# Cross-attention with relative bias, expert-choice routing, routed and shared expert layers

A Trainium2 kernel in raw Bass, and a series of changes to it. Each change is traced through the code, then its result is given.

The kernel runs phases in turn: attention over 128 batches, routing of tokens to 16 experts, the routed expert feed-forward, and a shared expert that also adds the routed outputs back. In each long phase the sync queue moves tiles between DRAM and two-slot SBUF buffers, the tensor engine writes PSUM, and the scalar, vector and Pool engines evacuate and combine. Every engine walks the same sequence of steps: a few peeled with Python integers, a `Fori` loop with symbolic indices that handles two slots per trip, and a peeled tail. Counting semaphores order the engines; those raised in the steps are awaited at thresholds computed from the step number. `wait` skips a threshold that is a Python integer of zero or less, and `at_least` and `below` return True for symbolic indices.

## The inputs

The reference program's inputs, by name, type and shape:

~~~text
x: float32 [128, 128, 256]
ctx_1024: float32 [128, 128, 256]
L0_xattn_Wq: float32 [256, 256]
L0_xattn_bq: float32 [256]
L0_xattn_Wk: float32 [256, 256]
L0_xattn_bk: float32 [256]
L0_xattn_Wv: float32 [256, 256]
L0_xattn_bv: float32 [256]
L0_xattn_rel_emb: float32 [16, 249]
L0_ffn_gate_w: float32 [16, 256]
L0_ffn_Wg: float32 [16, 512, 256]
L0_ffn_Wu: float32 [16, 512, 256]
L0_ffn_Wd: float32 [16, 256, 512]
L0_ffn_Ws_g: float32 [512, 256]
L0_ffn_Ws_u: float32 [512, 256]
L0_ffn_Ws_d: float32 [256, 512]
~~~

## The kernel

This version passes the check below. Parts that the changes do not touch are left out, as marked.

~~~python
import concourse.bass as bass
from concourse import mybir
from contextlib import ExitStack
B, S, D = 128, 128, 256
H = 16
DK = D // H
E = 16
F = 512
CAP = S * 2 // E
P = 128
DC = D // P
FC = F // P
G = 4
GH = H // G
VW = DK + 1
EPS = 1e-5
LOWEST = -3.0e38
MAXLEN = 125
RELS = 2 * S - 1
fp32 = mybir.dt.float32
f32r = mybir.dt.float32r
u32 = mybir.dt.uint32
ALU = mybir.AluOpType
ACT = mybir.ActivationFunctionType
AX = mybir.AxisListType
def head_of(group, j):
    return (j // 2) * (H // 2) + 2 * group + j % 2
def wait(eng, sem, n):
    if not (isinstance(n, int) and n <= 0):
        eng.wait_ge(sem, n)
def count(eng, n):
    if not isinstance(n, int):
        eng.compute_val(n)
    return n
def batches(eng, body):
    for b in range(4):
        body(b, b % 2)
    with eng.Fori(2, B // 2 - 1) as i:
        for s in range(2):
            body(2 * i + s, s)
    for b in range(B - 2, B):
        body(b, b % 2)
def at_least(b, n):
    return not isinstance(b, int) or b >= n
def below(b, n):
    return not isinstance(b, int) or b < n
def attention_phase(nc, sem, x, ctx_in, wq, wk, wv, bq, bk, bv, rel, gate, x1_d, xn_d, lg_d):
    with ExitStack() as ctx:
        def sb(name, shape, dt=fp32):
            return ctx.enter_context(nc.sbuf_tensor(name, shape, dt))
        def pb(name, shape):
            return ctx.enter_context(nc.psum_tensor(name, shape, fp32))
        ident = sb("a_ident", [P, P])
        flip = sb("flip", [P, P])
        wq_s = sb("wq_s", [P, DC, D])
        wk_s = sb("wk_s", [P, DC, D])
# ... lines 57 to 60 left out
        bv_row = sb("bv_row", [1, D])
        bv_all = sb("bv_all", [P, D])
        bias_in = sb("bias_in", [P, H, S])
        nbias = sb("nbias", [P, G, GH, S])
# ... lines 65 to 113 left out
        v_done = sem("v_done")
        q_done = sem("q_done")
        kT_done = sem("kT_done")
        v1_done = sem("v1_done")
# ... lines 118 to 138 left out
        def rounds(b, s):
            return b // 2 + 1 if isinstance(b, int) else (b - s) // 2 + 1
        block = ctx.enter_context(nc.Block())
        @block.sync
        def _(sp):
# ... lines 144 to 146 left out
            sp.dma_start(gate_s[:, :, :], gate.rearrange("(c p) n -> p c n", p=P)).then_inc(const_ld, 16)
            with nc.allow_non_contiguous_dma(reason="a bias vector is spread over the partitions once"):
                sp.dma_start(bq_s[:, :], bq.rearrange("(c p) -> p c", p=P)).then_inc(const_ld, 16)
                sp.dma_start(bk_s[:, :], bk.rearrange("(c p) -> p c", p=P)).then_inc(const_ld, 16)
# ... lines 151 to 165 left out
            load_x(2, 0)
            def store_rows(b, s):
                sp.wait_ge(x1_done, b + 1)
                sp.dma_start(x1_d[b], x1[s][:, :]).then_inc(x1_st[s], 16)
                sp.wait_ge(x2_done, b + 1)
                sp.dma_start(xn_d[b], x2[s][:, :]).then_inc(x2_st[s], 16)
            def store_logits(b, s):
                sp.wait_ge(lg_done, b + 1)
                sp.dma_start(lg_d[b], lg[s][:, :]).then_inc(lg_st[s], 16)
            def body(b, s):
                if below(b, B - 3):
                    load_x(b + 3, 1 - s)
                if below(b, B - 2):
                    load_ctx(b + 2, s)
                if at_least(b, 1):
                    store_rows(b - 1, 1 - s)
                if at_least(b, 2):
                    store_logits(b - 2, s)
            for b in range(4):
                body(b, b % 2)
            with sp.Fori(2, B // 2 - 2) as i:
                for s in range(2):
                    body(2 * i + s, s)
            for b in range(B - 4, B):
                body(b, b % 2)
            store_rows(B - 1, 1)
            store_logits(B - 2, 0)
            store_logits(B - 1, 1)
            for s in range(2):
                for done in (x1_st[s], x2_st[s], lg_st[s]):
                    sp.wait_ge(done, 16 * B // 2)
        @block.gpsimd
        def _(pool):
            pool.memset(ident[:, :], 0.0).then_inc(ident0, 1)
            pool.memset(flip[:, :], 0.0).then_inc(ident0, 1)
            pool.memset(parity[:, :], 0.0).then_inc(par0, 1)
            pool.memset(ppow[:, :], -0.5)
            pool.memset(epsc[:, :], EPS)
            pool.wait_ge(ident0, 2)
            pool.affine_select(out=flip[:, :], in_=flip[:, :], compare_op=ALU.not_equal, fill=-1.0,
                               base=1 - P, pattern=[[1, P]], channel_multiplier=1).then_inc(flip_made, 1)
            pool.affine_select(out=ident[:, :], in_=ident[:, :], compare_op=ALU.not_equal, fill=1.0,
                               base=0, pattern=[[-1, P]], channel_multiplier=1).then_inc(const_pool, 1)
            pool.wait_ge(const_ld, 16 * (7 + H))
            pool.partition_broadcast(bv_all[:, :], bv_row[0:1, :], channels=P).then_inc(const_pool, 1)
            pool.wait_ge(const_pool, 2)
            def keep_residual(b, s):
                pool.wait_ge(x_ld[s], 16 * rounds(b, s))
                wait(pool, x1_done, b - 1)
                pool.tensor_tensor(xb[s][:, :], xt[s][:, :], bv_all[:, :], ALU.add).then_inc(xb_done, 1)
            def inverse_root(b, s, stats, mv, rs, eps, rstd):
                pool.wait_ge(stats, b + 1)
                pool.tensor_tensor(rs[s][:, 1:2], mv[s][:, 1:2], epsc[:, :], ALU.add).then_inc(eps, 1)
                pool.wait_ge(eps, b + 1)
                pool.tensor_tensor(rs[s][:, 0:1], rs[s][:, 1:2], ppow[:, :], ALU.pow).then_inc(rstd, 1)
            keep_residual(0, 0)
            inverse_root(0, 0, stats1, mv1, rs1, eps1, rstd1)
            keep_residual(1, 1)
            inverse_root(1, 1, stats1, mv1, rs1, eps1, rstd1)
            def second_norm(b, s):
                inverse_root(b, s, stats2, mv2, rs2, eps2, rstd2)
                ready, used, stored = count(pool, b + 1), count(pool, b - 1), count(pool, 16 * (rounds(b, s) - 1))
                pool.wait_ge(const_pool, 2)
                pool.wait_ge(rstd2, ready)
                wait(pool, x2t_done, used)
                wait(pool, x2_st[s], stored)
                pool.tensor_scalar(x2[s][:, :], x1[s][:, :], mv2[s][:, 0:1], rs2[s][:, 0:1],
                                   ALU.subtract, ALU.mult).then_inc(x2_done, 1)
            def body(b, s):
                if at_least(b, 1):
                    second_norm(b - 1, 1 - s)
                if below(b, B - 2):
                    inverse_root(b + 2, s, stats1, mv1, rs1, eps1, rstd1)
                pool.wait_ge(att_done, b + 1)
                if at_least(b, 2):
                    pool.wait_ge(x1_st[s], 16 * (rounds(b, s) - 1))
                pool.tensor_tensor(x1[s][:, :], att[s][:, :], xb[s][:, :], ALU.add).then_inc(x1_done, 1)
                if below(b, B - 2):
                    keep_residual(b + 2, s)
            batches(pool, body)
            second_norm(B - 1, 1)
        @block.tensor
        def _(pe):
            pe.wait_ge(const_ld, 16 * (7 + H))
            pe.wait_ge(const_pool, 1)
            pe.wait_ge(flip_made, 1)
            for g in range(G):
                for j in range(GH):
                    last = pe.matmul(s_ps[g][:, j, :], flip[:, :], bias_in[:, head_of(g, j), :], start=True, stop=True)
            last.then_inc(flipped, 1)
            def transposes(b, s):
                pe.wait_ge(xn_done, b + 1)
                pe.wait_ge(c_ld[s], 16 * rounds(b, s))
                wait(pe, q_done, 4 * b)
                wait(pe, kT_done, b)
                for c in range(DC):
# ... lines 262 to 265 left out
            def project_qk(b, s):
                pe.wait_ge(xcT_done, b + 1)
                for w, o in ((wq_s, 0), (wk_s, DC)):
                    for m in range(DC):
                        for c in range(DC):
                            last = pe.matmul(front[:, o + m, :], w[:, c, m * P:(m + 1) * P], xcT[s][:, o + c, :],
                                             start=c == 0, stop=c == DC - 1)
                last.then_inc(qk_done, 1)
            def project_v(b, s):
                wait(pe, lg_done, b - 2)
# ... lines 276 to 280 left out
            def scores(b, s):
                if isinstance(b, int) and b == 0:
                    pe.wait_ge(const_dve, 6)
                wait(pe, max_done, H * b)
                pe.wait_ge(q_done, 4 * (b + 1))
                pe.wait_ge(kT_done, b + 1)
                for j in range(GH):
# ... lines 288 to 292 left out
            def probs_T(b, s, g):
# ... lines 294 to 296 left out
                elif g == 2:
                    if below(b, B - 1):
                        pe.wait_ge(v1_done, b + 2)
                    if at_least(b, 3):
                        pe.wait_ge(x2T_done, b - 2)
                elif g == 3:
                    pe.wait_ge(pT_done, 4 * b + 2)
                else:
                    wait(pe, pT_done, 4 * b)
                bank = ring[1] if g == 2 else ring[0]
                for j in range(GH):
                    last = pe.transpose(bank[:, j, :], pr[s][:, g, j, :], ident[:, :])
# ... lines 309 to 319 left out
            def rows_T(b, s):
                pe.wait_ge(x2_done, b + 1)
                pe.wait_ge(pT_done, 4 * b + 7 if not isinstance(b, int) or b < B - 1 else 4 * B)
                for c in range(DC):
                    last = pe.transpose(ring[1][:, c, :], x2[s][:, c * P:(c + 1) * P], ident[:, :])
# ... lines 325 to 335 left out
            def body(b, s):
                if below(b, B - 1):
                    transposes(b + 1, 1 - s)
                if at_least(b, 2):
                    logits(b - 2, s)
                probs_T(b, s, 0)
                if below(b, B - 1):
                    project_qk(b + 1, 1 - s)
                    project_v(b + 1, 1 - s)
                probs_T(b, s, 1)
                weigh_values(b, s, 0)
                probs_T(b, s, 2)
                weigh_values(b, s, 1)
                probs_T(b, s, 3)
                if below(b, B - 1):
                    scores(b + 1, 1 - s)
                weigh_values(b, s, 2)
                weigh_values(b, s, 3)
                if at_least(b, 1):
                    rows_T(b - 1, 1 - s)
            batches(pe, body)
            logits(B - 2, 0)
            pe.wait_ge(lg_done, B - 1)
            rows_T(B - 1, 1)
            logits(B - 1, 1)
        @block.scalar
        def _(act):
            def front_T(b, s):
                act.wait_ge(t_done, b + 1)
                wait(act, v_done, b - 1)
                act.activation(xcT[s][:, :, :], front[:, :, :], ACT.Copy).then_inc(xcT_done, 1)
            def keys(b, s):
                act.wait_ge(q_done, 4 * (b + 1))
                wait(act, s_done, b - 1)
                for c in range(DC):
                    last = act.activation(kT[s][:, c, :], front[:, DC + c, :], ACT.Identity, bias=bk_s[:, c:c + 1])
                last.then_inc(kT_done, 1)
            def values(b, s):
                act.wait_ge(v_done, b + 1)
                wait(act, av_done, b - 1)
                act.activation(v1[s][:, :, 0:DK],
                               ring[1][:, 0:2, :].rearrange("p a (h d) -> p (a h) d", d=DK),
                               ACT.Copy).then_inc(v1_done, 1)
            def exps(b, s, g):
                wait(act, pt_done, 4 * (b - 2) + g + 1)
                for j in range(GH):
                    act.wait_ge(max_done, H * b + GH * g + j + 1)
                    act.activation(pr[s][:, g, j, :], sc[s][:, g, j, :], ACT.Exp,
                                   bias=nmax[s][:, g, j:j + 1], scale=-1.0).then_inc(exp_done, 1)
            def rows(b, s):
                act.wait_ge(x2t_done, b + 1)
# ... lines 387 to 398 left out
            def body(b, s):
                if below(b, B - 1):
                    front_T(b + 1, 1 - s)
                if at_least(b, 2):
                    logits(b - 2, s)
                exps(b, s, 0)
                if below(b, B - 1):
                    keys(b + 1, 1 - s)
                exps(b, s, 1)
                if below(b, B - 1):
                    values(b + 1, 1 - s)
                exps(b, s, 2)
                exps(b, s, 3)
                if at_least(b, 1):
                    rows(b - 1, 1 - s)
# ... lines 414 to 418 left out
        def _(dve):
# ... lines 420 to 434 left out
            def stats(src, b, s, st, mv, var, done):
                dve.bn_stats(st[s][:, :], src[s][:, :]).then_inc(var, 1)
                ready = count(dve, b + 1)
                dve.wait_ge(const_dve, 6)
                dve.wait_ge(var, ready)
                dve.bn_aggr(mv[s][:, :], st[s][:, :]).then_inc(done, 1)
            def stats_in(b, s):
# ... lines 442 to 449 left out
            def queries(b, s):
                dve.wait_ge(qk_done, b + 1)
                wait(dve, s_done, b - 1)
                for c in range(DC):
                    for j in range(2):
                        dve.tensor_scalar(qm[s][:, c, j, :], front[:, c, :], bq_s[:, c:c + 1], parity[:, j:j + 1],
                                          ALU.add, ALU.mult).then_inc(q_done, 1)
            def add_bias_and_max(b, s, g):
                ready, used = count(dve, b + 1), count(dve, H * (b - 2) + GH * (g + 1))
                dve.wait_ge(const_dve, 6)
                if g == 0:
                    dve.wait_ge(s_done, ready)
                wait(dve, exp_done, used)
                for j in range(GH):
                    dve.tensor_tensor_reduce(out=sc[s][:, g, j, :], in0=s_ps[g][:, j, :], in1=nbias[:, g, j, :],
# ... lines 465 to 488 left out
            def body(b, s):
                add_bias_and_max(b, s, 0)
                if at_least(b, 1):
                    stats_out(b - 1, 1 - s)
                add_bias_and_max(b, s, 1)
                add_bias_and_max(b, s, 2)
                probs_out(b, s, 0)
                add_bias_and_max(b, s, 3)
                if below(b, B - 1):
                    queries(b + 1, 1 - s)
                probs_out(b, s, 1)
                if below(b, B - 2):
                    stats_in(b + 2, s)
                probs_out(b, s, 2)
                if below(b, B - 2):
                    norm_in(b + 2, s)
                probs_out(b, s, 3)
                normalise(b, s)
            batches(dve, body)
            stats_out(B - 1, 1)
def routing_phase(nc, sem, lg_d, gidx, wts, idx_col):
    HALF = E * CAP // P
    with ExitStack() as ctx:
        def sb(name, shape, dt=fp32):
            return ctx.enter_context(nc.sbuf_tensor(name, shape, dt))
# ... lines 514 to 525 left out
        idx_ps = ctx.enter_context(nc.psum_tensor("r_idx_ps", [P, HALF, P], fp32))
# ... lines 527 to 536 left out
        def _(sp):
            sp.dma_start(raw[:, :, :], lg_d[:, :, :]).then_inc(lg_ld, 16)
        @block.gpsimd
        def _(pool):
            pool.memset(ident[:, :], 0.0).then_inc(zeroed, 1)
            pool.iota(first_row[:, :], pattern=[[0, 1]], base=0, channel_multiplier=S).then_inc(rows_made, 1)
            pool.wait_ge(zeroed, 1)
            pool.affine_select(out=ident[:, :], in_=ident[:, :], compare_op=ALU.not_equal, fill=1.0,
                               base=0, pattern=[[-1, P]], channel_multiplier=1).then_inc(ident_made, 1)
        @block.scalar
        def _(act):
            act.wait_ge(step, 2)
            act.activation(ex[:, :, :], rest[:, :, :], ACT.Exp).then_inc(exp_done, 1)
        @block.tensor
        def _(pe):
            pe.wait_ge(ident_made, 1)
            pe.wait_ge(places, 1)
            for half in range(HALF):
                last = pe.transpose(idx_ps[:, half, :], place_f[:, half * P:(half + 1) * P], ident[:, :])
            last.then_inc(turned, 1)
        @block.vector
        def _(dve):
            def over_experts(t):
                return t[:, :, :].rearrange("p e t -> p t e")
            def per_token(t):
                return t[:, :].rearrange("p (o t) -> p o t", o=1).to_broadcast([P, E, S])
            dve.wait_ge(lg_ld, 16)
            dve.tensor_reduce(top[:, :], over_experts(raw), AX.X, ALU.max).then_inc(step, 1)
            dve.wait_ge(step, 1)
            dve.tensor_tensor(rest[:, :, :], raw[:, :, :], per_token(top), ALU.subtract).then_inc(step, 1)
            dve.wait_ge(exp_done, 1)
            dve.tensor_reduce(tot[:, :], over_experts(ex), AX.X, ALU.add).then_inc(step, 1)
            dve.wait_ge(step, 3)
            dve.reciprocal(inv[:, :], tot[:, :]).then_inc(step, 1)
            dve.wait_ge(step, 4)
            dve.tensor_tensor(score[:, :, :], ex[:, :, :], per_token(inv), ALU.mult).then_inc(step, 1)
            dve.wait_ge(step, 5)
            for e in range(E):
                dve.max(wts[:, e, 0:8], score[:, e, :]).then_inc(step, 1)
            dve.wait_ge(step, 5 + E)
            for e in range(E):
                dve.max_index(place[:, e, 0:8], wts[:, e, 0:8], score[:, e, :]).then_inc(step, 1)
            for e in range(E):
                dve.match_replace(rest[:, e, :], wts[:, e, 0:8], score[:, e, :], -1.0).then_inc(step, 1)
            dve.wait_ge(step, 5 + 3 * E)
            for e in range(E):
                dve.max(wts[:, e, 8:16], rest[:, e, :]).then_inc(step, 1)
            dve.wait_ge(step, 5 + 4 * E)
            for e in range(E):
                dve.max_index(place[:, e, 8:16], wts[:, e, 8:16], rest[:, e, :]).then_inc(step, 1)
            dve.wait_ge(rows_made, 1)
            dve.wait_ge(step, 5 + 5 * E)
            dve.tensor_copy(place_f[:, :], place[:, :, :].rearrange("p e r -> p (e r)")).then_inc(places, 1)
            dve.tensor_copy(first_row_f[:, :], first_row[:, :]).then_inc(places, 1)
            dve.wait_ge(places, 2)
            dve.tensor_scalar(gidx[:, :], place_f[:, :], first_row_f[:, :], None, ALU.add)
            dve.wait_ge(turned, 1)
            dve.tensor_copy(idx_col[:, :, :], idx_ps[:, :, :])
def expert_phase(nc, sem, xn_rows, wg, wu, wd, gidx, wts, eo_d):
    Q = 4
    R = CAP // Q
    N = R * P
    with ExitStack() as ctx:
        def sb(name, shape, dt=fp32):
            return ctx.enter_context(nc.sbuf_tensor(name, shape, dt))
        def pb(name, shape):
            return ctx.enter_context(nc.psum_tensor(name, shape, fp32))
        ident = sb("e_ident", [P, P])
        raw = [sb(f"e_raw{k}", [P, DC * F]) for k in range(3)]
        whi = [[sb(f"e_whi{k}{s}", [P, DC * F], f32r) for s in range(2)] for k in range(3)]
        wlo = [[sb(f"e_wlo{k}{s}", [P, DC * F], f32r) for s in range(2)] for k in range(3)]
# ... lines 608 to 621 left out
        ident0 = sem("e_ident0")
        ident_made = sem("e_ident_made")
        w_ld = [sem(f"e_w_ld{k}") for k in range(3)]
        whi_done = sem("e_whi_done")
        wlo_done = sem("e_wlo_done")
        idx_done = sem("e_idx_done")
        we_done = sem("e_we_done")
        xg_ld = [sem(f"e_xg_ld{s}") for s in range(2)]
        xt_done = sem("e_xt_done")
        xhi_done = sem("e_xhi_done")
        xlo_done = sem("e_xlo_done")
# ... lines 633 to 640 left out
        y_st = [sem(f"e_y_st{s}") for s in range(2)]
        block = ctx.enter_context(nc.Block())
        w_src = [wg, wu, wd]
        def steps(eng, body):
            for e in range(2):
                for q in range(Q):
                    body(e, e % 2, q)
            with eng.Fori(1, E // 2 - 1) as i:
                for es in range(2):
                    for q in range(Q):
                        body(2 * i + es, es, q)
            for e in range(E - 2, E):
                for q in range(Q):
                    body(e, e % 2, q)
        def rounds(n, s):
            return n // 2 + 1 if isinstance(n, int) else (n - s) // 2 + 1
        @block.sync
        def _(sp):
            def load_weight(e, k):
                wait(sp, wlo_done, 3 * e + k - 2)
                sp.dma_start(raw[k][:, :].rearrange("p (c n) -> p c n", c=D // P if k < 2 else F // P),
                             w_src[k][e].rearrange("(c p) n -> p c n", p=P)).then_inc(w_ld[k], 16)
            for e in range(2):
                for k in range(3):
                    load_weight(e, k)
            def body(e, es, q):
                n = Q * e + q
                sp.wait_ge(ya_done, n + 1)
                sp.wait_ge(yb_done, n + 1)
                sp.dma_start(eo_d[:, e, q * R:(q + 1) * R, :], yo[q % 2][:, :, :]).then_inc(y_st[q % 2], 16)
                if q > 0 and below(e, E - 2):
                    load_weight(e + 2, q - 1)
            steps(sp, body)
            for s in range(2):
                sp.wait_ge(y_st[s], 16 * E * Q // 2)
        @block.gpsimd
        def _(pool):
            pool.memset(ident[:, :], 0.0).then_inc(ident0, 1)
            pool.wait_ge(ident0, 1)
            pool.affine_select(out=ident[:, :], in_=ident[:, :], compare_op=ALU.not_equal, fill=1.0,
                               base=0, pattern=[[-1, P]], channel_multiplier=1).then_inc(ident_made, 1)
            def indices(e, es):
                if at_least(e, 2):
                    for s in range(2):
                        pool.wait_ge(xg_ld[s], 16 * R * (Q // 2) * (e - 1))
                pool.tensor_copy(idx_e[es][:, :], gidx[:, bass.ds(e * CAP, CAP)]).then_inc(idx_done, 1)
            def gather(n, e, es, q):
                ready, used = count(pool, e + 1), count(pool, n - 1)
                pool.wait_ge(ident_made, 1)
                if q == 0:
                    pool.wait_ge(idx_done, ready)
                wait(pool, xt_done, used)
                for r in range(R):
                    pool.indirect_dma_start(
                        out=xg[q % 2][:, r, :], out_offset=None, in_=xn_rows,
                        in_offset=bass.IndirectOffsetOnAxis(ap=idx_e[es][:, q * R + r:q * R + r + 1], axis=0),
                    ).then_inc(xg_ld[q % 2], 16)
            indices(0, 0)
            gather(0, 0, 0, 0)
            gather(1, 0, 0, 1)
            def body(e, es, q):
                n = Q * e + q
                if q == 1 and below(e, E - 1):
                    indices(e + 1, 1 - es)
                if q < Q - 2:
                    gather(n + 2, e, es, q + 2)
                elif below(e, E - 1):
                    gather(n + 2, e + 1, 1 - es, q + 2 - Q)
                for f in range(FC):
                    ready, used = count(pool, FC * n + f + 1), count(pool, n - 1)
                    pool.wait_ge(hhi_done, ready)
                    if f == 0:
                        wait(pool, y_done, used)
                    pool.tensor_tensor(hlo[q % 2][:, f, :], hid[f % 2][:, :], hhi[q % 2][:, f, :].bitcast(fp32),
                                       ALU.subtract).then_inc(hlo_done, 1)
            steps(pool, body)
        @block.tensor
        def _(pe):
            pe.wait_ge(ident_made, 1)
            def slots_T(n, q):
                pe.wait_ge(xg_ld[q % 2], 16 * R * rounds(n, q % 2))
                wait(pe, xlo_done, n)
                for r in range(R):
                    for c in range(DC):
                        last = pe.transpose(x_ps[:, c, r * P:(r + 1) * P], xg[q % 2][:, r, c * P:(c + 1) * P],
                                            ident[:, :])
                last.then_inc(xt_done, 1)
            def up(n, e, es, q, f):
                if f == 0:
                    pe.wait_ge(xlo_done, n + 1)
                    pe.wait_ge(xhi_done, n + 1)
                    if q == 0:
                        pe.wait_ge(wlo_done, 3 * (e + 1))
                wait(pe, hid_done, FC * n + f - 1)
                for k, bank in ((0, g_ps[f % 2]), (1, u_ps[f % 2])):
# ... lines 736 to 753 left out
            def body(e, es, q):
                n = Q * e + q
                up(n, e, es, q, 0)
                if q > 0:
                    down(n - 1, es, q - 1)
                elif at_least(e, 1):
                    down(n - 1, 1 - es, Q - 1)
                up(n, e, es, q, 1)
                if below(e, E - 1) or q < Q - 1:
                    slots_T(n + 1, (q + 1) % Q)
                up(n, e, es, q, 2)
                up(n, e, es, q, 3)
# ... lines 766 to 768 left out
        def _(act):
            def slots_hi(n, q):
                act.wait_ge(xt_done, n + 1)
                wait(act, gu_done, FC * (n - 1))
                act.activation(xhi[q % 2][:, :, :], x_ps[:, :, :], ACT.Copy).then_inc(xhi_done, 1)
            def out_half(n, e, es, q):
                act.wait_ge(y_done, n + 1)
                if at_least(n, 2):
                    act.wait_ge(y_st[q % 2], 16 * (rounds(n, q % 2) - 1))
                act.wait_ge(we_done, e + 1)
                for r in range(R // 2):
                    last = act.activation(yo[q % 2][:, r, :], y_ps[:, r, :], ACT.Copy,
                                          scale=w_e[es][:, q * R + r:q * R + r + 1])
                last.then_inc(ya_done, 1)
            slots_hi(0, 0)
            def hidden(n, q, f):
                act.wait_ge(gu_done, FC * n + f + 1)
                wait(act, hid_done, FC * n + f - 1)
                act.activation(act_g[f % 2][:, :], g_ps[f % 2][:, :], ACT.Gelu).then_inc(gelu_done, 1)
            def hidden_hi(n, q, f):
                act.wait_ge(hid_done, FC * n + f + 1)
                if f == 0:
                    wait(act, y_done, n - 1)
                act.activation(hhi[q % 2][:, f, :], hid[f % 2][:, :], ACT.Copy).then_inc(hhi_done, 1)
            def body(e, es, q):
                n = Q * e + q
                hidden(n, q, 0)
                hidden_hi(n, q, 0)
                if q > 0:
                    out_half(n - 1, e, es, q - 1)
                elif at_least(e, 1):
                    out_half(n - 1, e - 1, 1 - es, Q - 1)
                hidden(n, q, 1)
                hidden_hi(n, q, 1)
                if below(e, E - 1) or q < Q - 1:
                    slots_hi(n + 1, (q + 1) % Q)
                hidden(n, q, 2)
                hidden_hi(n, q, 2)
                hidden(n, q, 3)
                hidden_hi(n, q, 3)
            steps(act, body)
            out_half(E * Q - 1, E - 1, 1, Q - 1)
        @block.vector
        def _(dve):
            def weight_parts(e, es, k):
                dve.wait_ge(w_ld[k], 16 * (e + 1))
                wait(dve, y_done, Q * (e - 1))
                dve.tensor_copy(whi[k][es][:, :], raw[k][:, :]).then_inc(whi_done, 1)
                dve.wait_ge(whi_done, 3 * e + k + 1)
                dve.tensor_tensor(wlo[k][es][:, :], raw[k][:, :], whi[k][es][:, :].bitcast(fp32),
                                  ALU.subtract).then_inc(wlo_done, 1)
            def shares(e, es):
                wait(dve, ya_done, Q * (e - 1))
# ... lines 822 to 844 left out
            def body(e, es, q):
                n = Q * e + q
                product(n, q, 0)
                if q > 0:
                    out_half(n - 1, e, es, q - 1)
                elif at_least(e, 1):
                    out_half(n - 1, e - 1, 1 - es, Q - 1)
                product(n, q, 1)
                if below(e, E - 1) or q < Q - 1:
                    slots_lo(n + 1, (q + 1) % Q)
                product(n, q, 2)
                product(n, q, 3)
                if below(e, E - 1):
                    if q == 0:
                        shares(e + 1, 1 - es)
                    else:
                        weight_parts(e + 1, 1 - es, q - 1)
            steps(dve, body)
            out_half(E * Q - 1, E - 1, 1, Q - 1)
def shared_phase(nc, sem, xn_d, x1_d, sg, su, sd, idx_col, eo_d, out):
    Q = 4
    N = Q * S
    STEPS = B // Q
    HALF = E * CAP // P
    with ExitStack() as ctx:
        def sb(name, shape, dt=fp32):
            return ctx.enter_context(nc.sbuf_tensor(name, shape, dt))
        def pb(name, shape):
            return ctx.enter_context(nc.psum_tensor(name, shape, fp32))
        ident = sb("s_ident", [P, P])
        tok_i = sb("s_tok_i", [P, S], u32)
        tok = sb("s_tok", [P, S])
        raw = [sb(f"s_raw{k}", [P, DC * F]) for k in range(3)]
        whi = [sb(f"s_whi{k}", [P, DC * F], f32r) for k in range(3)]
        wlo = [sb(f"s_wlo{k}", [P, DC * F], f32r) for k in range(3)]
# ... lines 880 to 894 left out
        ident0 = sem("s_ident0")
        ident_made = sem("s_ident_made")
        tok_made = sem("s_tok_made")
        tok_done = sem("s_tok_done")
        w_ld = [sem(f"s_w_ld{k}") for k in range(3)]
        whi_done = sem("s_whi_done")
        wlo_done = sem("s_wlo_done")
        x_ld = [sem(f"s_x_ld{s}") for s in range(2)]
        r_ld = [sem(f"s_r_ld{s}") for s in range(2)]
        eo_ld = [sem(f"s_eo_ld{s}") for s in range(2)]
        xt_done = sem("s_xt_done")
        xhi_done = sem("s_xhi_done")
        xlo_done = sem("s_xlo_done")
        hot_done = sem("s_hot_done")
        gu_done = sem("s_gu_done")
        gelu_done = sem("s_gelu_done")
        hid_done = sem("s_hid_done")
        hhi_done = sem("s_hhi_done")
        hlo_done = sem("s_hlo_done")
        y_done = sem("s_y_done")
        o_done = sem("s_o_done")
        o_st = [sem(f"s_o_st{s}") for s in range(2)]
        block = ctx.enter_context(nc.Block())
        def steps(eng, body):
            for n in range(4):
                body(n, n % 2)
            with eng.Fori(2, STEPS // 2 - 1) as i:
                for s in range(2):
                    body(2 * i + s, s)
            for n in range(STEPS - 2, STEPS):
                body(n, n % 2)
        def rounds(n, s):
            return n // 2 + 1 if isinstance(n, int) else (n - s) // 2 + 1
        eo_v = eo_d.rearrange("b (h e) r d -> (e r) h b d", h=HALF)
        @block.sync
        def _(sp):
            def load(n, s):
                rows = bass.ds(n * Q, Q)
                wait(sp, xt_done, n - 1)
                sp.dma_start(xg[s][:, :, :], xn_d[rows].rearrange("b t d -> t b d")).then_inc(x_ld[s], 16)
                wait(sp, y_done, n - 1)
                for half in range(HALF):
                    sp.dma_start(eo[s][:, half, :, :], eo_v[:, half, rows, :]).then_inc(eo_ld[s], 16)
                wait(sp, o_done, n - 1)
                sp.dma_start(res[s][:, :, :], x1_d[rows].rearrange("b t d -> t b d")).then_inc(r_ld[s], 16)
            for k, w in enumerate((sg, su, sd)):
                sp.dma_start(raw[k][:, :].rearrange("p (c n) -> p c n", c=D // P if k < 2 else F // P),
                             w.rearrange("(c p) n -> p c n", p=P)).then_inc(w_ld[k], 16)
            load(0, 0)
            load(1, 1)
            def body(n, s):
                sp.wait_ge(o_done, n + 1)
                sp.dma_start(out[bass.ds(n * Q, Q)].rearrange("b t d -> t b d"), yo[s][:, :, :]).then_inc(o_st[s], 16)
                if below(n, STEPS - 2):
                    load(n + 2, s)
            steps(sp, body)
            for s in range(2):
                sp.wait_ge(o_st[s], 16 * STEPS // 2)
        @block.gpsimd
        def _(pool):
            pool.memset(ident[:, :], 0.0).then_inc(ident0, 1)
            pool.iota(tok_i[:, :], pattern=[[1, S]], base=0, channel_multiplier=0).then_inc(tok_made, 1)
            pool.wait_ge(ident0, 1)
            pool.affine_select(out=ident[:, :], in_=ident[:, :], compare_op=ALU.not_equal, fill=1.0,
                               base=0, pattern=[[-1, P]], channel_multiplier=1).then_inc(ident_made, 1)
            def body(n, s):
                for f in range(FC):
                    ready, used = count(pool, FC * n + f + 1), count(pool, n - 1)
                    pool.wait_ge(hhi_done, ready)
                    if f == 0:
                        wait(pool, y_done, used)
                    pool.tensor_tensor(hlo[s][:, f, :], hid[f % 2][:, :], hhi[s][:, f, :].bitcast(fp32),
                                       ALU.subtract).then_inc(hlo_done, 1)
            steps(pool, body)
        @block.tensor
        def _(pe):
            pe.wait_ge(ident_made, 1)
            def tokens_T(n, s):
                pe.wait_ge(x_ld[s], 16 * rounds(n, s))
                wait(pe, xlo_done, n)
                for r in range(Q):
                    for c in range(DC):
                        last = pe.transpose(x_ps[:, c, r * P:(r + 1) * P], xg[s][:, r, c * P:(c + 1) * P],
                                            ident[:, :])
                last.then_inc(xt_done, 1)
            def up(n, s, f):
                if f == 0:
# ... lines 982 to 991 left out
            def down(n, s):
# ... lines 993 to 1005 left out
                last.then_inc(y_done, 1)
            pe.wait_ge(wlo_done, 3)
            tokens_T(0, 0)
            def body(n, s):
                up(n, s, 0)
                if at_least(n, 1):
                    down(n - 1, 1 - s)
                up(n, s, 1)
                if below(n, STEPS - 1):
                    tokens_T(n + 1, 1 - s)
                up(n, s, 2)
                up(n, s, 3)
# ... lines 1018 to 1020 left out
        def _(act):
            def tokens_hi(n, s):
                act.wait_ge(xt_done, n + 1)
                wait(act, gu_done, FC * (n - 1))
                act.activation(xhi[s][:, :, :], x_ps[:, :, :], ACT.Copy).then_inc(xhi_done, 1)
            def hidden(n, s, f):
                act.wait_ge(gu_done, FC * n + f + 1)
                wait(act, hid_done, FC * n + f - 1)
                act.activation(act_g[f % 2][:, :], g_ps[f % 2][:, :], ACT.Gelu).then_inc(gelu_done, 1)
            def hidden_hi(n, s, f):
                act.wait_ge(hid_done, FC * n + f + 1)
                if f == 0:
                    wait(act, y_done, n - 1)
                act.activation(hhi[s][:, f, :], hid[f % 2][:, :], ACT.Copy).then_inc(hhi_done, 1)
            tokens_hi(0, 0)
            def body(n, s):
                hidden(n, s, 0)
                hidden_hi(n, s, 0)
                hidden(n, s, 1)
                hidden_hi(n, s, 1)
                if below(n, STEPS - 1):
                    tokens_hi(n + 1, 1 - s)
                hidden(n, s, 2)
                hidden_hi(n, s, 2)
                hidden(n, s, 3)
                hidden_hi(n, s, 3)
            steps(act, body)
        @block.vector
        def _(dve):
            for k in range(3):
                dve.wait_ge(w_ld[k], 16)
                dve.tensor_copy(whi[k][:, :], raw[k][:, :]).then_inc(whi_done, 1)
                dve.wait_ge(whi_done, k + 1)
                dve.tensor_tensor(wlo[k][:, :], raw[k][:, :], whi[k][:, :].bitcast(fp32),
                                  ALU.subtract).then_inc(wlo_done, 1)
            dve.wait_ge(tok_made, 1)
            dve.tensor_copy(tok[:, :], tok_i[:, :]).then_inc(tok_done, 1)
            dve.wait_ge(tok_done, 1)
            def tokens_lo(n, s):
                dve.wait_ge(xhi_done, n + 1)
                wait(dve, gu_done, FC * (n - 1))
                dve.tensor_tensor(xlo[s][:, :, :], x_ps[:, :, :], xhi[s][:, :, :].bitcast(fp32),
                                  ALU.subtract).then_inc(xlo_done, 1)
            def one_hot(n, s):
                wait(dve, y_done, n - 1)
                for half in range(HALF):
                    last = dve.tensor_tensor(
                        hot[s][:, half, :, :], tok[:, :].rearrange("p (o t) -> p o t", o=1).to_broadcast([P, Q, S]),
                        idx_col[:, half, bass.ds(n * Q, Q)].rearrange("p (b o) -> p b o", o=1)
                        .to_broadcast([P, Q, S]), ALU.is_equal)
                last.then_inc(hot_done, 1)
            def product(n, s, f):
                dve.wait_ge(gelu_done, FC * n + f + 1)
                wait(dve, hlo_done, FC * n + f - 1)
                dve.tensor_tensor(hid[f % 2][:, :], u_ps[f % 2][:, :], act_g[f % 2][:, :],
                                  ALU.mult).then_inc(hid_done, 1)
            def finish(n, s):
                dve.wait_ge(y_done, n + 1)
                dve.wait_ge(r_ld[s], 16 * rounds(n, s))
                if at_least(n, 2):
                    dve.wait_ge(o_st[s], 16 * (rounds(n, s) - 1))
                dve.tensor_tensor(yo[s][:, :, :], y_ps[:, :, :], res[s][:, :, :], ALU.add).then_inc(o_done, 1)
            tokens_lo(0, 0)
            def body(n, s):
                product(n, s, 0)
                if at_least(n, 1):
                    finish(n - 1, 1 - s)
                product(n, s, 1)
                if below(n, STEPS - 1):
                    tokens_lo(n + 1, 1 - s)
                product(n, s, 2)
                one_hot(n, s)
                product(n, s, 3)
            steps(dve, body)
            finish(STEPS - 1, 1)
def program(nc, x, ctx_in, wq, bq, wk, bk, wv, bv, rel, gate, wg, wu, wd, sg, su, sd, out):
    x1_d = nc.dram_tensor("x1_rows", [B, S, D], fp32).ap()
    xn_d = nc.dram_tensor("normed_rows", [B, S, D], fp32).ap()
    lg_d = nc.dram_tensor("router_logits", [B, E, S], fp32).ap()
    eo_d = nc.dram_tensor("expert_outputs", [B, E, CAP, D], fp32).ap()
    with ExitStack() as ctx:
        def sem(name):
            return ctx.enter_context(nc.semaphore(name))
        attention_phase(nc, sem, x, ctx_in, wq, wk, wv, bq, bk, bv, rel, gate, x1_d, xn_d, lg_d)
        gidx = ctx.enter_context(nc.sbuf_tensor("gidx", [P, E * CAP], u32))
        wts = ctx.enter_context(nc.sbuf_tensor("wts", [P, E, CAP], fp32))
        idx_col = ctx.enter_context(nc.sbuf_tensor("idx_col", [P, E * CAP // P, B], fp32))
# ... lines 1108 to 1110 left out
_INS = ["x", "ctx_1024", "L0_xattn_Wq", "L0_xattn_bq", "L0_xattn_Wk", "L0_xattn_bk", "L0_xattn_Wv", "L0_xattn_bv",
        "L0_xattn_rel_emb", "L0_ffn_gate_w", "L0_ffn_Wg", "L0_ffn_Wu", "L0_ffn_Wd", "L0_ffn_Ws_g", "L0_ffn_Ws_u",
        "L0_ffn_Ws_d"]
def kernel(**inputs):
# ... lines 1115 to 1125 left out
    args = [nc.dram_tensor(f"in_{n}", laid[n].shape, mybir.dt.from_np(laid[n].dtype), kind="ExternalInput").ap()
            for n in _INS]
    out = nc.dram_tensor("out_0", (B, S, D), fp32, kind="ExternalOutput").ap()
# ... lines 1129 to 1132 left out
~~~

## The check

Each version is built for the chip and then run in the instruction-level simulator with its race detector on. The run must end, and the outputs must be finite and agree with the reference within bounds. A version can fail by a data race (a PSUM bank conflict among them), a semaphore race, a deadlock, NaN or inf, wrong values, a read of memory that it has not written, or a refusal by the build. The simulator fills memory that was never written with NaN and refuses most reads of bytes that still belong to an earlier tile.

## Change 1, to the kernel above

~~~diff
--- before.py
+++ after.py
@@ -33,9 +33,9 @@
         eng.compute_val(n)
     return n
 def batches(eng, body):
-    for b in range(4):
+    for b in range(2):
         body(b, b % 2)
-    with eng.Fori(2, B // 2 - 1) as i:
+    with eng.Fori(1, B // 2 - 1) as i:
         for s in range(2):
             body(2 * i + s, s)
     for b in range(B - 2, B):
@@ -181,9 +181,9 @@
                     store_rows(b - 1, 1 - s)
                 if at_least(b, 2):
                     store_logits(b - 2, s)
-            for b in range(4):
+            for b in range(2):
                 body(b, b % 2)
-            with sp.Fori(2, B // 2 - 2) as i:
+            with sp.Fori(1, B // 2 - 2) as i:
                 for s in range(2):
                     body(2 * i + s, s)
             for b in range(B - 4, B):
@@ -656,20 +656,20 @@
             return n // 2 + 1 if isinstance(n, int) else (n - s) // 2 + 1
         @block.sync
         def _(sp):
-            def load_weight(e, k):
-                wait(sp, wlo_done, 3 * e + k - 2)
-                sp.dma_start(raw[k][:, :].rearrange("p (c n) -> p c n", c=D // P if k < 2 else F // P),
-                             w_src[k][e].rearrange("(c p) n -> p c n", p=P)).then_inc(w_ld[k], 16)
-            for e in range(2):
+            def load_weights(e):
                 for k in range(3):
-                    load_weight(e, k)
+                    wait(sp, wlo_done, 3 * e + k - 2)
+                    sp.dma_start(raw[k][:, :].rearrange("p (c n) -> p c n", c=D // P if k < 2 else F // P),
+                                 w_src[k][e].rearrange("(c p) n -> p c n", p=P)).then_inc(w_ld[k], 16)
+            load_weights(0)
+            load_weights(1)
             def body(e, es, q):
                 n = Q * e + q
+                if q == 0 and below(e, E - 2):
+                    load_weights(e + 2)
                 sp.wait_ge(ya_done, n + 1)
                 sp.wait_ge(yb_done, n + 1)
                 sp.dma_start(eo_d[:, e, q * R:(q + 1) * R, :], yo[q % 2][:, :, :]).then_inc(y_st[q % 2], 16)
-                if q > 0 and below(e, E - 2):
-                    load_weight(e + 2, q - 1)
             steps(sp, body)
             for s in range(2):
                 sp.wait_ge(y_st[s], 16 * E * Q // 2)
@@ -916,9 +916,9 @@
         o_st = [sem(f"s_o_st{s}") for s in range(2)]
         block = ctx.enter_context(nc.Block())
         def steps(eng, body):
-            for n in range(4):
+            for n in range(2):
                 body(n, n % 2)
-            with eng.Fori(2, STEPS // 2 - 1) as i:
+            with eng.Fori(1, STEPS // 2 - 1) as i:
                 for s in range(2):
                     body(2 * i + s, s)
             for n in range(STEPS - 2, STEPS):
~~~

The change starts the `Fori` loops of `batches`, the attention store loop and the shared `steps` two steps earlier, and gathers the three loads for expert `e + 2` into `load_weights`, called at `q == 0` ahead of the `yo` store. Two things are to be checked: whether the loops' waits hold at `b = 2` and `n = 2`, and whether each `wlo_done` count awaited there can arrive before that store issues.

With `Fori(1, B // 2 - 1)` the batches run 0, 1, then 2 to 125, then 126 and 127. At symbolic b = 2 `probs_T` awaits `x2T_done` at 0 and Pool awaits `x1_st[0]` at 16 * (2 - 1) = 16, batch 0's store. At n = 2 the shared `finish(n - 1, 1 - s)` awaits `o_st[1]` at 0. These loops hold.

In the expert phase at e = 0, q = 0, SP enters `load_weights(2)` and awaits `wlo_done` at 4, 5 and 6 before it may store `yo[0]` for n = 0. DVE produces those counts with `weight_parts(e + 1, 1 - es, q - 1)`, last in its bodies n = 1, 2 and 3.

In body n = 3 ACT reaches `out_half` for n = 2, which awaits `y_st[0]` at 16: the store SP has not issued. ACT's `hidden(n, q, 1)` is queued behind it, so the `act_g` that DVE's `product(n, q, 1)` multiplies is never made. The `weight_parts` call for count 6 follows that product. `wlo_done` stops at 5, SP never stores, and the ring is closed.

Verdict: it deadlocks.

Result: the version deadlocked.

~~~text
DeadlockException: Deadlock detected!
simulate(): machine quiescent with 32 timeline(s) still parked — deadlock:
  core 0 I-2049: parked on SemWait { wait: SyncWait { sync_type: semaphore, id: 162, ant_name: Some("e_wlo_done"), wait_mode: sem_ge_imm, wait_value: Some(6), wait_reg: None }, receive_overhead_ns: 0 }
  core 0 I-2351: parked on SemWait { wait: SyncWait { sync_type: semaphore, id: 173, ant_name: Some("e_hhi_done"), wait_mode: sem_ge_imm, wait_value: Some(14), wait_reg: None }, receive_overhead_ns: 35 }
  core 0 I-2353: parked on DeviceAcquire { device: Engine { engine: Pool, component: WAIT_STAGE }, role: OTHER, parts: DeviceParts { mask: 65535, mode: 0 } }
  core 0 I-2355: parked on DeviceAcquire { device: Engine { engine: Pool, component: WAIT_STAGE }, role: OTHER, parts: DeviceParts { mask: 65535, mode: 0 } }
[cut]
~~~

## Change 2, to the kernel above

~~~diff
--- before.py
+++ after.py
@@ -33,9 +33,9 @@
         eng.compute_val(n)
     return n
 def batches(eng, body):
-    for b in range(4):
+    for b in range(2):
         body(b, b % 2)
-    with eng.Fori(2, B // 2 - 1) as i:
+    with eng.Fori(1, B // 2 - 1) as i:
         for s in range(2):
             body(2 * i + s, s)
     for b in range(B - 2, B):
@@ -181,9 +181,9 @@
                     store_rows(b - 1, 1 - s)
                 if at_least(b, 2):
                     store_logits(b - 2, s)
-            for b in range(4):
+            for b in range(2):
                 body(b, b % 2)
-            with sp.Fori(2, B // 2 - 2) as i:
+            with sp.Fori(1, B // 2 - 2) as i:
                 for s in range(2):
                     body(2 * i + s, s)
             for b in range(B - 4, B):
@@ -201,6 +201,7 @@
             pool.memset(parity[:, :], 0.0).then_inc(par0, 1)
             pool.memset(ppow[:, :], -0.5)
             pool.memset(epsc[:, :], EPS)
+            pool.memset(bv_all[:, :], 0.0)
             pool.wait_ge(ident0, 2)
             pool.affine_select(out=flip[:, :], in_=flip[:, :], compare_op=ALU.not_equal, fill=-1.0,
                                base=1 - P, pattern=[[1, P]], channel_multiplier=1).then_inc(flip_made, 1)
@@ -235,6 +236,7 @@
                 if at_least(b, 1):
                     second_norm(b - 1, 1 - s)
                 if below(b, B - 2):
+                    keep_residual(b + 2, s)
                     inverse_root(b + 2, s, stats1, mv1, rs1, eps1, rstd1)
                 pool.wait_ge(att_done, b + 1)
                 if at_least(b, 2):
@@ -916,9 +918,9 @@
         o_st = [sem(f"s_o_st{s}") for s in range(2)]
         block = ctx.enter_context(nc.Block())
         def steps(eng, body):
-            for n in range(4):
+            for n in range(2):
                 body(n, n % 2)
-            with eng.Fori(2, STEPS // 2 - 1) as i:
+            with eng.Fori(1, STEPS // 2 - 1) as i:
                 for s in range(2):
                     body(2 * i + s, s)
             for n in range(STEPS - 2, STEPS):
~~~

The change starts the `batches`, attention store and shared loops two steps earlier, adds a `memset` of `bv_all`, and calls `keep_residual(b + 2, s)` also before `inverse_root`, keeping the later call. Two things are to be checked: whether the `memset` of `bv_all` is ordered before `partition_broadcast` writes it, and whether the `x1_done` count that the added call awaits can be reached at that point.

The added `pool.memset(bv_all[:, :], 0.0)` carries no `then_inc`. The next wait, `pool.wait_ge(ident0, 2)`, counts only the memsets of `ident` and `flip`. Before `pool.partition_broadcast(bv_all[:, :], bv_row[0:1, :], channels=P)` stands one more, `pool.wait_ge(const_ld, 16 * (7 + H))`, 368, which counts DMA arrivals. `pool.wait_ge(const_pool, 2)` comes after the broadcast.

The Trainium skill (GPSIMD Engine Reference) states that consecutive Pool instructions are no barrier between the eight Q7 cores: one core may start an instruction while others still write an earlier one's output. The two writes cover the same 128 partitions of `bv_all`, and no semaphore makes the zeros land before the broadcast. That is a write-after-write race.

The added `keep_residual(b + 2, s)` is a second fault. At b = 0 it awaits `x1_done` at 1, and the only instruction raising `x1_done` is the `x1[s]` addition further down the same Pool body. That lies in `batches(pool, body)`, after the preamble, so the race on `bv_all` is met first.

Verdict: it fails with a data race.

Result: the version failed with a data race.

~~~text
RaceCondition: Single-core race (core 0)
WRITE(bv_all) without proper synchronization with prior op WRITE(bv_all) which is Pool instruction #10, but this WRITE is only synchronized with Pool instructions through #6.
Prior Instruction I-219 :  PL Memset out=[dt.float32@bv_all_set:[[256, 128], [1, 256]]] mode=Const constant=0 
Current Instruction I-228 :  PL PartitionBroadcast wait:S[const_ld]>=368 out=[dt.float32@bv_all_set:[[256, 128], [1, 256]]] in=[dt.float32@bv_row_set:[[256, 1], [1, 256]]] isa_opcode=240 verify=True op_name=PartitionBroadcast _channels=128  update:S[const_pool]++1
~~~

## Change 3, to the kernel above

~~~diff
--- before.py
+++ after.py
@@ -33,9 +33,9 @@
         eng.compute_val(n)
     return n
 def batches(eng, body):
-    for b in range(4):
+    for b in range(2):
         body(b, b % 2)
-    with eng.Fori(2, B // 2 - 1) as i:
+    with eng.Fori(1, B // 2 - 1) as i:
         for s in range(2):
             body(2 * i + s, s)
     for b in range(B - 2, B):
@@ -181,9 +181,9 @@
                     store_rows(b - 1, 1 - s)
                 if at_least(b, 2):
                     store_logits(b - 2, s)
-            for b in range(4):
+            for b in range(2):
                 body(b, b % 2)
-            with sp.Fori(2, B // 2 - 2) as i:
+            with sp.Fori(1, B // 2 - 2) as i:
                 for s in range(2):
                     body(2 * i + s, s)
             for b in range(B - 4, B):
@@ -235,6 +235,7 @@
                 if at_least(b, 1):
                     second_norm(b - 1, 1 - s)
                 if below(b, B - 2):
+                    keep_residual(b + 2, s)
                     inverse_root(b + 2, s, stats1, mv1, rs1, eps1, rstd1)
                 pool.wait_ge(att_done, b + 1)
                 if at_least(b, 2):
@@ -916,9 +917,9 @@
         o_st = [sem(f"s_o_st{s}") for s in range(2)]
         block = ctx.enter_context(nc.Block())
         def steps(eng, body):
-            for n in range(4):
+            for n in range(2):
                 body(n, n % 2)
-            with eng.Fori(2, STEPS // 2 - 1) as i:
+            with eng.Fori(1, STEPS // 2 - 1) as i:
                 for s in range(2):
                     body(2 * i + s, s)
             for n in range(STEPS - 2, STEPS):
~~~

The change starts the `batches`, attention store and shared loops two steps earlier, and adds a call of `keep_residual(b + 2, s)` before `inverse_root` in the pool body, keeping the later call. Two things are to be checked: whether the `x1_done` count that the added call awaits can be reached at that point, and whether `xb[s]` still holds batch `b` when `x1[s]` is formed from it.

Pool's body at b = 0 skips `second_norm` and enters the added `keep_residual(2, 0)`. There `wait(pool, x1_done, b - 1)` has the integer threshold 1. The one instruction that raises `x1_done` is `pool.tensor_tensor(x1[s][:, :], att[s][:, :], xb[s][:, :], ALU.add).then_inc(x1_done, 1)`, and its first execution is in this same body, below the added call.

Pool takes its instructions in program order. The count is 0, the wait needs 1, and the increment is queued behind the wait on the same engine, so Pool waits for itself. No other engine raises `x1_done`; SP's `store_rows(0, 0)` needs the same count of 1, so batch 0 is never stored and the run cannot end.

`xb[0]` holds batch 0 from the `keep_residual(0, 0)` ahead of the loop, and the `x1[0]` addition is its reader. The added call would put batch 2 into `xb[0]` before that read, a second fault. It is never reached, because the `x1_done` wait stands in front of the write.

Verdict: it deadlocks.

Result: the version deadlocked.

~~~text
DeadlockException: Deadlock detected!
simulate(): machine quiescent with 25 timeline(s) still parked — deadlock:
  Core 0: PL waits for an instruction of its own.
  The program has branches, so an instruction said to be still to come may never run.
  Core 0: PL is stuck at I-243 (TensorTensor, kernel.py:215): x1_done (Sem132) is 0 and must be >= 1. PL I-249 (TensorTensor, kernel.py:243) would add 1, but comes 3 instructions after this wait, on the same engine; 5 more instructions would add to it.
  Core 0: SP is stuck at I-88 (EventSemaphore, just before kernel.py:158): xn_done (Sem116) is 2 and mus
~~~

## Change 4, to the kernel above

~~~diff
--- before.py
+++ after.py
@@ -33,9 +33,9 @@
         eng.compute_val(n)
     return n
 def batches(eng, body):
-    for b in range(4):
+    for b in range(2):
         body(b, b % 2)
-    with eng.Fori(2, B // 2 - 1) as i:
+    with eng.Fori(1, B // 2 - 1) as i:
         for s in range(2):
             body(2 * i + s, s)
     for b in range(B - 2, B):
@@ -181,9 +181,9 @@
                     store_rows(b - 1, 1 - s)
                 if at_least(b, 2):
                     store_logits(b - 2, s)
-            for b in range(4):
+            for b in range(2):
                 body(b, b % 2)
-            with sp.Fori(2, B // 2 - 2) as i:
+            with sp.Fori(1, B // 2 - 2) as i:
                 for s in range(2):
                     body(2 * i + s, s)
             for b in range(B - 4, B):
@@ -916,9 +916,9 @@
         o_st = [sem(f"s_o_st{s}") for s in range(2)]
         block = ctx.enter_context(nc.Block())
         def steps(eng, body):
-            for n in range(4):
+            for n in range(2):
                 body(n, n % 2)
-            with eng.Fori(2, STEPS // 2 - 1) as i:
+            with eng.Fori(1, STEPS // 2 - 1) as i:
                 for s in range(2):
                     body(2 * i + s, s)
             for n in range(STEPS - 2, STEPS):
~~~

The change peels two iterations instead of four in `batches`, the attention store loop and the shared `steps`, and starts each `Fori` at 1. Two things are to be checked: whether waits emitted without the integer guards, such as `x2T_done` at `b - 2` in `probs_T`, have the right thresholds at `b = 2`, and whether the shared `finish` waits correctly on `o_st[s]` when first called from the loop.

At symbolic b = 2 `at_least(b, 3)` returns True, so `probs_T` emits `pe.wait_ge(x2T_done, b - 2)` with threshold 0, which passes; at b = 3 it is 1, the value the peeled form had. Pool's `second_norm(b - 1, 1 - s)` at b = 2 awaits `x2t_done` at 0 and `x2_st[1]` at 16 * (1 - 1) = 0, right for the first use of `x2[1]`. Its `x1_st[0]` threshold is 16, batch 0's store. The `batches` loop ends at 125, where `below(b, B - 2)` is truly 125 < 126; SP's loop ends at 123, where `below(b, B - 3)` is 123 < 125.

In the shared phase the looped body at n = 2 calls `finish(1, 1)`. `at_least` is True, and the threshold on `o_st[1]` is 16 * ((1 - 1) // 2) = 0: `yo[1]` has no earlier store to wait for. At n = 3 `finish(2, 0)` awaits `o_st[0]` at 16, the store SP issued in its body n = 0. Each of these thresholds equals the integer form or is zero.

Verdict: it passes the check.

Result: the version passed the check.

## Change 5, on top of change 4

~~~diff
--- before.py
+++ after.py
@@ -685,11 +685,9 @@
                         pool.wait_ge(xg_ld[s], 16 * R * (Q // 2) * (e - 1))
                 pool.tensor_copy(idx_e[es][:, :], gidx[:, bass.ds(e * CAP, CAP)]).then_inc(idx_done, 1)
             def gather(n, e, es, q):
-                ready, used = count(pool, e + 1), count(pool, n - 1)
-                pool.wait_ge(ident_made, 1)
                 if q == 0:
-                    pool.wait_ge(idx_done, ready)
-                wait(pool, xt_done, used)
+                    pool.wait_ge(idx_done, e + 1)
+                wait(pool, xt_done, n - 1)
                 for r in range(R):
                     pool.indirect_dma_start(
                         out=xg[q % 2][:, r, :], out_offset=None, in_=xn_rows,
~~~

The change drops the early `count` calls and the `ident_made` wait from `gather`, passing the `idx_done` and `xt_done` thresholds directly to the waits. Two things are to be checked: whether every reader of the expert `ident` is still ordered after `ident_made`, and whether each `indirect_dma_start` still follows its `idx_e[es]` write and the last read of the `xg[q % 2]` it overwrites.

The expert `ident` is written by Pool's `memset` and `affine_select`, the latter raising `ident_made`. Its readers are the transposes in `slots_T`, on PE, and the first line of that PE program is `pe.wait_ge(ident_made, 1)`. A gather's operands are `xg`, `xn_rows` and `idx_e`, so the wait removed from `gather` protected no operand of its DMA.

With Q = 4 the slot q % 2 equals n % 2. Gather n overwrites what gather n - 2 filled; `slots_T(n - 2)` reads it and raises `xt_done` to n - 1 on its last transpose, and PE finishes matmuls in order. `wait(pool, xt_done, n - 1)` asks for exactly that count. Thresholds -1 and 0 belong to the opening gathers, which fill fresh slots.

`indices(e + 1, 1 - es)` runs at q = 1 and raises `idx_done` to e + 2; the next expert's first gather, issued at q = 2, awaits e + 2, and its three others follow on the same queue. The removed `count` calls only evaluated these thresholds sooner. Each DMA still follows its index write and its slot's last reader.

Verdict: it passes the check.

Result: the version passed the check.

## Change 6, on top of change 4

~~~diff
--- before.py
+++ after.py
@@ -365,7 +365,7 @@
                 wait(act, v_done, b - 1)
                 act.activation(xcT[s][:, :, :], front[:, :, :], ACT.Copy).then_inc(xcT_done, 1)
             def keys(b, s):
-                act.wait_ge(q_done, 4 * (b + 1))
+                act.wait_ge(qk_done, b + 1)
                 wait(act, s_done, b - 1)
                 for c in range(DC):
                     last = act.activation(kT[s][:, c, :], front[:, DC + c, :], ACT.Identity, bias=bk_s[:, c:c + 1])
~~~

The change makes `keys` on the scalar engine wait for `qk_done` at `b + 1` instead of `q_done` at `4 * (b + 1)` before reading `front`. Two things are to be checked: whether `transposes` still waits for both readers before `front` is rewritten, and whether the reads of `front` by `keys` and `queries` are kept from meeting in one PSUM bank.

`transposes(b, s)` rewrites `front` only after `wait(pe, q_done, 4 * b)` and `wait(pe, kT_done, b)`. Per batch `queries` raises `q_done` DC * 2 = 4 times and `keys` raises `kT_done` once after its last read. Both readers are counted, so the rewrite stays safe.

`project_qk` fills blocks `o + m` = 0 to 3 of `front`, each 128 fp32 columns: 512 columns, 2 KiB, one PSUM bank. Its last matmul raises `qk_done` to b + 1. DVE's `queries` awaits that count and reads blocks 0 and 1 in four instructions; ACT's `keys` now awaits the same count and reads blocks 2 and 3. In the version it starts from, `q_done` at 4 * (b + 1) kept `keys` behind all four DVE reads. Now one increment releases both engines, and no line orders them against each other.

The Trainium skill (PSUM — Partial Sum Buffer) states that two engines on one bank and quadrant collide even when both only read and the columns are disjoint, and that colliding reads return wrong data. Both read all 128 partitions, so the conflict is real on the chip too.

Verdict: it fails with a data race.

Result: the version failed with a data race.

~~~text
PsumBankConflict: PSUM bank conflict (core 0): Activation READ(front) and the earlier DVE READ(front) both use PSUM bank 4, partitions 0-31, and nothing orders them: the earlier instruction is DVE instruction #19 and engine Activation is only synchronized with DVE instructions through #12. Two engines may not access one 2048-byte PSUM bank within the same 32-partition quadrant at the same time, reads included and whether or not their bytes overlap (here partitions 0-127 on DVE and 0-127 on Activation): the bank is one single-ported RAM per partition and the hardware does not arbitrate. On trn2 the NEFF runs to completion and NRT reports TRAINIUM_NC_ERROR_TYPE_PSUM_COLLISION (NRT_EXEC_COMPLETED_WITH_ERR, code 1004), a colliding read can return corrupted data and a colliding Activation or DVE write is mostly dropped; measured for every pairing of a PE write, an Activation read or write and a DVE read or write in one block, clean across quadrants and across banks. Order the two with a semaphore wait, or put them on different banks. (neuron-cc's scheduler fences such pairs, in a pass concourse does not run; Tile serializes the accesses to each PSUM bank.)
[cut]
~~~
